# A change to a kernel

A Trainium2 kernel in raw Bass. Each change is traced through the code before it is run; then its result is given, and at the end why.

## The inputs

From the reference program:

~~~python
kernel_name = 'mk_xattn_ffn_d2_seqx_r8_b5cb1b'
~~~

The reference program's inputs, by name, type and shape:

~~~text
x: float32 [4, 512, 128]
ctx_1024: float32 [4, 77, 128]
mask_Bx1xSxS2_ik1: int32 [4, 1, 512, 77]
L0_xattn_W_q: float32 [128, 128]
L0_xattn_b_q: float32 [128]
L0_xattn_W_k: float32 [128, 128]
L0_xattn_b_k: float32 [128]
L0_xattn_W_v: float32 [128, 128]
L0_xattn_b_v: float32 [128]
L0_xattn_W_o: float32 [128, 128]
L0_xattn_b_o: float32 [128]
L0_ffn_ln1_g: float32 [128]
L0_ffn_ln1_b: float32 [128]
L0_ffn_ln2_g: float32 [128]
L0_ffn_ln2_b: float32 [128]
L0_ffn_wq: float32 [128, 128]
L0_ffn_bq: float32 [128]
L0_ffn_wk: float32 [128, 128]
L0_ffn_bk: float32 [128]
L0_ffn_wv: float32 [128, 128]
L0_ffn_bv: float32 [128]
L0_ffn_wo: float32 [128, 128]
L0_ffn_bo: float32 [128]
L0_ffn_gate_w: float32 [128, 8]
L0_ffn_gate_b: float32 [8]
L0_ffn_w1: float32 [8, 128, 512]
L0_ffn_b1: float32 [8, 512]
L0_ffn_w2: float32 [8, 512, 128]
L0_ffn_b2: float32 [8, 128]
L1_xattn_Wq: float32 [128, 128]
L1_xattn_bq: float32 [128]
L1_xattn_Wkv: float32 [128, 256]
L1_xattn_bkv: float32 [256]
L1_xattn_Wo: float32 [128, 128]
L1_xattn_bo: float32 [128]
L1_ffn_w_router: float32 [128]
L1_ffn_W1: float32 [128, 512]
L1_ffn_b1: float32 [512]
L1_ffn_W2: float32 [512, 128]
L1_ffn_b2: float32 [128]
~~~

## The kernel

This version passes the check below. Parts that the changes do not touch are left out, as marked.

~~~python
from contextlib import ExitStack
import concourse.bass as bass
from concourse import mybir
F32 = mybir.dt.float32
BF16 = mybir.dt.bfloat16
I32 = mybir.dt.int32
ALU = mybir.AluOpType
ACT = mybir.ActivationFunctionType
AX = mybir.AxisListType
B, S, D, SC = 4, 512, 128, 77
H = 16
DK = D // H
P = 128
NT = S // P
G, HG = 4, 4
NE, F = 8, 512
NF = F // P
TOPK = S // 2
EPS = 1e-5
PROD = 9 * DK
ALIBI = 6
CORNER = S - (S - SC) - 1
BIG = 2.0 ** 60
QSCALE = DK ** -0.5
MAXROW = P - 3
SCP = 96
W_NAMES = ["q0", "k0", "v0", "o0", "q1", "k1", "v1", "o1", "q2", "k2", "v2", "o2"]
C_NAMES = ["bq0", "bk0", "bq1", "bk1", "bq2", "bk2", "g1", "c1", "g2", "c2"]
R_NAMES = ["bv0", "bo0", "bv1", "bo1", "bv2", "bo2", "fb2", "router"]
RING = 3
NPROBS = [8, 4]
LEAD = 8
KINDS = {
    "load": (None, [("sp", 2.0)], []),
    "ctx": ("act_took", [("pe", 0.2), ("act", 0.3)], ["load"]),
    "mask": ("act_took", [("dve", 0.4), ("pe", 0.4), ("act", 0.5)], ["load"]),
    "z": ("act_took", [("pe", 0.9), ("act", 0.5)], ["norm"]),
    "q": ("act_took", [("pe", 1.0), ("act", 0.5)], ["z"]),
    "k": ("act_took", [("pe", 1.0), ("act", 0.5)], ["z"]),
    "rows": ("act_took", [("pe", 0.5), ("act", 0.5), ("dma", 2.5)], ["parts"]),
    "o": ("act_took", [("pe", 0.9), ("act", 0.5)], ["heads"]),
    "hot": ("act_took", [("pe", 0.5), ("act", 0.5)], ["logit"]),
    "ctxkv": ("dve_took", [("pe", 0.4), ("dve", 0.4)], ["ctx"]),
    "v": ("dve_took", [("pe", 0.9), ("dve", 0.9)], ["z"]),
    "heads": ("dve_took", [("pe", 0.9), ("dve", 0.5)], ["strips"]),
    "attn": ("dve_took", [("pe", 0.9), ("dve", 0.6)], ["o"]),
    "logit": ("dve_took", [("pe", 0.4), ("dve", 1.0)], ["z"]),
    "bias": ("dve_took", [("pe", 0.4), ("dve", 0.6)], ["hot"]),
    "rank": ("dve_took", [("pe", 0.9), ("dve", 6.0)], ["score"]),
    "max": ("max_taken", [("pe", 0.25), ("dve", 0.6)], ["split", "ctxsplit"]),
    "exp": ("probs", [("pe", 0.25), ("act", 0.48)], ["rows"]),
    "up": ("mid", [("pe", 0.9), ("act", 0.6)], ["z"]),
    "fup": ("mid", [("pe", 0.9), ("act", 0.6)], ["z"]),
    "split": (None, [("dve", 2.2), ("dma", 8.0)], ["q", "k"]),
    "ctxsplit": (None, [("dve", 0.8), ("dma", 8.0)], ["ctxkv"]),
    "parts": (None, [("dve", 0.6)], ["max"]),
    "pv": (None, [("pe", 0.8)], ["exp"]),
    "strips": (None, [("act", 0.5)], ["pv"]),
    "stats": (None, [("dve", 1.9), ("pool", 1.0)], ["attn", "acc", "load", "norm"]),
    "norm": (None, [("dve", 0.9)], ["stats"]),
    "residual": (None, [("pool", 1.0)], []),
    "base": (None, [("dve", 0.6)], []),
    "down": (None, [("pe", 0.9)], ["up", "fup"]),
    "acc": (None, [("dve", 1.0)], ["down"]),
    "score": (None, [("dve", 2.0), ("act", 1.5)], ["norm"]),
    "sum": (None, [("dve", 1.2)], ["down", "score"]),
    "out": (None, [("dve", 1.1)], ["sum"]),
}
USES_RING = {k for k, kind in KINDS.items() if kind[0]}
class Step:
    def __init__(self, st, kind, a=0, x=0):
        self.st, self.kind, self.a, self.x = st, kind, a, x
        self.n, self.bank, self.freed = 0, None, None
def attention_steps(st, a):
    steps, groups = [], G
    per = HG * NT if a == 1 else NT
    exps = HG * NT if a == 1 else HG
    emitted = 0
    def add(kind, x=0):
        steps.append(Step(st, kind, a, x))
    def take(n):
        nonlocal emitted
        for _ in range(n):
            if emitted < groups * per:
                add("max", emitted)
            emitted += 1
            if a == 1:
                if emitted % per == 0 and emitted <= groups * per:
                    add("parts", emitted // per - 1)
                if emitted % per == 3 and per < emitted < (groups + 1) * per:
                    add("rows", emitted // per - 1)
    if a == 1:
        take(per + LEAD)
    else:
        take(groups * per)
        add("parts")
        add("rows")
    total = groups * exps
    for e in range(total + 12):
        if e < total:
            add("exp", e)
            if a == 1:
                take(1)
        if e >= 5 and (e - 5) % HG == 0 and (e - 5) // HG < total // HG:
            k = (e - 5) // HG
            add("pv", k)
            if (k + 1) % (exps // HG) == 0:
                add("strips", (k + 1) // (exps // HG) - 1)
        if e >= exps + 4 and (e - exps - 4) % exps == 3 and (e - exps - 4) // exps < groups:
            add("heads", (e - exps - 4) // exps)
    have = {s.x for s in steps if s.kind == "heads"}
    for g in range(groups):
        if g not in have:
            add("heads", g)
    add("o")
    add("attn")
    return steps
def stream_steps(st):
    steps = []
    def add(kind, a=0, x=0):
        steps.append(Step(st, kind, a, x))
    if st == 0:
        add("load")
        add("ctx")
        add("mask")
        add("ctxkv")
        add("stats", 0)
        add("ctxsplit")
        add("norm", 0)
        add("residual", 0)
        add("z", 0)
        add("q", 0)
        add("split", 0, 0)
        steps += attention_steps(0, 0)
        add("stats", 1)
        add("norm", 1)
        add("stats", 2)
        add("residual", 1)
        add("norm", 2)
        add("z", 1)
        add("q", 1)
        add("k", 1)
        add("v", 1)
        add("split", 1, 0)
        add("split", 1, 1)
        steps += attention_steps(0, 1)
    else:
        add("load")
        add("stats", 0)
        add("base")
        add("norm", 0)
        add("z", 0)
        add("ctx")
        add("logit")
        add("up", 0, (0, 0))
        add("up", 0, (0, 1))
        add("hot")
        add("ctxkv")
        add("bias")
        add("ctxsplit")
        tiles = [(e, f) for e in range(NE) for f in range(NF)]
        for n, (e, f) in enumerate(tiles):
            if n + 2 < len(tiles):
                add("up", 0, tiles[n + 2])
            add("down", 0, (e, f))
            if f == NF - 1:
                add("acc", 0, e)
        add("stats", 1)
        add("residual", 2)
        add("norm", 1)
        add("z", 2)
        add("q", 2)
        add("split", 2, 0)
        steps += attention_steps(1, 2)
        add("stats", 2)
        add("norm", 2)
        add("z", 3)
        add("score")
        add("fup", 0, 0)
        add("fup", 0, 1)
        add("rank")
        for f in range(NF):
            if f + 2 < NF:
                add("fup", 0, f + 2)
            add("down", 1, (0, f))
        add("sum")
        add("out")
    seen = {}
    for s in steps:
        key = KINDS[s.kind][0] or s.kind
        s.n = seen.get(key, 0)
        seen[key] = s.n + 1
    ring = [s for s in steps if s.kind in USES_RING]
    for u, s in enumerate(ring):
        s.bank = u % RING
        if u >= RING:
            before = ring[u - RING]
            s.freed = (KINDS[before.kind][0], before.n + 1)
        else:
            before = [b for v, b in enumerate(ring) if v % RING == s.bank][-1]
            s.freed = (KINDS[before.kind][0], 0)
    return steps, seen
STEPS, TOTAL = zip(*[stream_steps(st) for st in range(2)])
def merged():
    free = {}
    done = [{}, {}]
    bank_free = [{}, {}]
    at, order = [0, 0], []
    starts = {}
    def start(q):
        ready = [done[q.st].get(k, 0.0) for k in KINDS[q.kind][2]]
        if q.kind == "exp" and q.a == 1:
            ready = [starts.get(("rows", q.x // (HG * NT)), 0.0)]
        if q.bank is not None:
            ready.append(bank_free[q.st].get(q.bank, 0.0))
        engine = KINDS[q.kind][1][0][0]
        return max([free.get(engine, 0.0)] + ready)
    while any(at[st] < len(STEPS[st]) for st in range(2)):
        ways = [(start(STEPS[st][at[st]]), at[st] / len(STEPS[st]), st) for st in range(2) if at[st] < len(STEPS[st])]
        when, _, st = min(ways)
        q = STEPS[st][at[st]]
        at[st] += 1
        order.append(q)
        for engine, us in KINDS[q.kind][1]:
            when = when if engine == "dma" else max(when, free.get(engine, 0.0))
            when += us
            if engine != "dma":
                free[engine] = when
        done[st][q.kind] = when
        if q.kind == "rows" and q.a == 1:
            starts["rows", q.x] = when
        if q.bank is not None:
            bank_free[st][q.bank] = when
    return order
def find(st, kind, a=None, x=None):
    return next(s for s in STEPS[st] if s.kind == kind and a in (None, s.a) and x in (None, s.x))
def build(nc, t):
    ctx = ExitStack()
    def sb(name, shape, dt=F32):
        return ctx.enter_context(nc.sbuf_tensor(name, shape, dt))
    def bank(name):
        return ctx.enter_context(nc.psum_tensor(name, [P, 512], F32))
    def sem(name):
        return ctx.enter_context(nc.semaphore(name))
    with ctx:
        w_sb = sb("w_sb", [P, len(W_NAMES), D])
        W = {n: w_sb[:, k, :] for k, n in enumerate(W_NAMES)}
        c_sb = sb("c_sb", [P, len(C_NAMES)])
        C = {n: c_sb[:, k:k + 1] for k, n in enumerate(C_NAMES)}
        qbias = sb("qbias", [P, 3])
        r_sb = sb("r_sb", [P, len(R_NAMES), D])
        R = {n: r_sb[:, k, :] for k, n in enumerate(R_NAMES)}
        gate_w = sb("gate_w", [P, NE])
        gate_b = sb("gate_b", [P, NE])
        w1 = sb("w1", [P, NE, F])
        b1 = sb("b1", [P, NE, NF])
        w2 = sb("w2", [P, NE, NF, D])
        b2 = sb("b2", [NE, D])
        fw1 = sb("fw1", [P, F])
        fb1 = sb("fb1", [P, NF])
        fw2 = sb("fw2", [P, NF, D])
        ident = sb("ident", [P, P])
        identb = sb("identb", [P, P], BF16)
        eye4 = sb("eye4", [SC, HG, SC], BF16)
        lower = sb("lower", [P, P])
        falling = sb("falling", [P, NE])
        halfneg = sb("halfneg", [P, NT])
        slopes = sb("slopes", [SC, 3, H, SC], BF16)
        corner = sb("corner", [SC, P], BF16)
        x0 = sb("x0", [P, NT, D])
        x1 = sb("x1", [P, NT, D])
        u1 = sb("u1", [P, NT, D])
        y = sb("y", [P, NT, D])
        x2 = sb("x2", [P, NT, D])
        x3 = sb("x3", [P, NT, D])
        mask_in = sb("mask_in", [P, NT, SC], I32)
        mask_neg = sb("mask_neg", [P, NT, SC], BF16)
        maskT = sb("maskT", [SCP, S], BF16)
        logit = sb("logit", [P, NT, NE])
        top = sb("top", [P, NT])
        hot = sb("hot", [P, NT, NE])
        pick = sb("pick", [P, NT, NE])
        hotT = sb("hotT", [NE, S])
        score = sb("score", [P, NT])
        junk = sb("junk", [P, S])
        counts = sb("counts", [P, NT, 3])
        rank = sb("rank", [P, NT])
        esig = sb("esig", [P, NT])
        weight = sb("weight", [P, NT])
        kp = sb("kp", [P, 3, S], BF16)
        qst01 = sb("qst01", [P, H, S], BF16)
        qst = [qst01, qst01, sb("qst2", [P, H, S], BF16)]
        kst = [sb("kst0", [P, H, SCP], BF16), sb("kst1", [P, H, S], BF16), sb("kst2", [P, H, SCP], BF16)]
        vx = [sb("vx0", [SCP, 1, H, 32]), sb("vx1", [P, NT, H, 32]), sb("vx2", [SCP, 1, H, 32])]
        class Stream:
            def __init__(self, st):
                def own(name, shape, dt=F32):
                    return sb(f"{name}_{st}", shape, dt)
                self.z = own("z", [P, NT, D])
                self.zT = own("zT", [P, S])
                self.res = own("res", [P, NT, D])
                self.stats = own("stats", [P, NT, 6])
                self.meanvar = own("meanvar", [P, NT, 2])
                self.vareps = own("vareps", [P, NT])
                self.rstd = own("rstd", [P, NT])
                self.lin = own("lin", [P, S])
                self.rest = own("rest", [P, S])
                self.qp = own("qp", [P, 3, S], BF16)
                self.ctx_in = own("ctx_in", [SC, D])
                self.ctxT = own("ctxT", [P, SC])
                self.kc = own("kc", [P, SC])
                self.kcr = own("kcr", [P, SC])
                self.kcp = own("kcp", [P, 3, SC], BF16)
                self.negmax = own("negmax", [P, NT, H])
                self.negrest = own("negrest", [P, NT, H])
                self.negp = own("negp", [P, NT, 3, H], BF16)
                self.mT = own("mT", [3 * H, S], BF16)
                self.probs = own("probs", [P, NPROBS[st], S])
                self.strips = self.lin
                self.rden = own("rden", [P, NT, HG])
                self.ring = [bank(f"ring{st}_{k}") for k in range(RING)]
                self.acc = bank(f"acc{st}")
        streams = [Stream(0), Stream(1)]
        mid = streams[1].probs
        counted = {
            "sync": "x_loaded ctx_loaded mask_loaded kctx_filled q_filled k_filled rows_filled stored",
            "tensor": "for_act for_dve max_scores scores for_mid pv_done down_done",
            "scalar": "act_took probs mid strips_ready sig_ready",
            "vector": "dve_took max_taken mask_num var_ready z_ready split_done kctx_parts kctx_lin max_parts "
                      "base_ready acc_done score_ready weight_ready summed out_ready",
            "gpsimd": "rstd_ready res_ready",
        }
        batch_counts = [{
            "x_loaded": 16 * (1 - st), "ctx_loaded": 16, "mask_loaded": 16 * (1 - st), "kctx_filled": 16 * 9,
            "stored": 16 * st, "q_filled": 16 * 9 * (2 - st), "k_filled": 16 * 9 * (1 - st),
            "rows_filled": 16 * sum(q.kind == "rows" for q in STEPS[st]),
            "for_act": TOTAL[st]["act_took"], "for_dve": TOTAL[st]["dve_took"], "max_scores": TOTAL[st]["max_taken"],
            "scores": TOTAL[st]["probs"], "for_mid": TOTAL[st].get("mid", 0), "pv_done": TOTAL[st]["pv"],
            "down_done": TOTAL[st].get("down", 0), "strips_ready": G * (2 - st), "sig_ready": st,
            "mask_num": 1 - st, "var_ready": 3, "z_ready": 3, "split_done": TOTAL[st]["split"], "kctx_parts": 1,
            "kctx_lin": 1, "max_parts": TOTAL[st]["parts"], "base_ready": st, "acc_done": NE * st,
            "score_ready": st, "weight_ready": st, "summed": st, "out_ready": st,
            "rstd_ready": 3, "res_ready": TOTAL[st]["residual"],
            "act_took": TOTAL[st]["act_took"], "dve_took": TOTAL[st]["dve_took"], "max_taken": TOTAL[st]["max_taken"],
            "probs": TOTAL[st]["probs"], "mid": TOTAL[st].get("mid", 0),
        } for st in range(2)]
        signals = [{n: sem(f"{n}_{st}") for names in counted.values() for n in names.split()} for st in range(2)]
        sig0, sig1 = signals
        per_batch = {signals[st][n]: count for st in range(2) for n, count in batch_counts[st].items()}
        consts, consts2, ones, ones1, cleared, cleared1, padded, pool_chain, qbias_ready, dma_order = (
            sem(n) for n in ("consts", "consts2", "ones", "ones1", "cleared", "cleared1", "padded", "pool_chain",
                             "qbias_ready", "dma_order"))
        chains = [sem(f"dve_chain{k}") for k in range(3)]
        def start_at_one(eng, name):
            for st in range(2):
                for n in counted[name].split():
                    eng.sem_inc(signals[st][n], 1)
        def counter(eng):
            def at(semaphore, b, count):
                per = per_batch[semaphore]
                if isinstance(b, int):
                    return per * b + (1 + count)
                value = eng.alloc_register()
                eng.reg_add(value, eng.to_reg(per * b), 1 + count)
                return value
            return at
        def run(eng, body):
            for q in STEPS[0]:
                body(0, q, 0)
            with eng.Fori(0, B - 1) as j:
                for q in merged():
                    body(j + 1 if q.st == 0 else j, q, 1)
            for q in STEPS[1]:
                body(B - 1, q, 2)
        N_CONST, N_CONST2 = 7, 16
        block = ctx.enter_context(nc.Block())
        @block.sync
        def _(sp):
            start_at_one(sp, "sync")
            def constants():
                for dst, name in [(ident, "ident"), (halfneg, "halfneg"), (c_sb, "c"), (w_sb, "w"),
                                  (identb, "identb"), (eye4, "eye4")]:
                    sp.dma_start(dst[:], t[name]).then_inc(consts, 16)
                sp.dma_start(r_sb[:], t["r"].partition_broadcast(P)).then_inc(consts, 16)
                sp.wait_ge(cleared, 3)
                sp.dma_start(kst[0][MAXROW:P, :, 0:SC], t["kones"][:, :, 0:SC]).then_inc(ones, 16)
            def constants_of_later_steps():
                sp.wait_ge(cleared1, 3)
                sp.dma_start(kst[1][MAXROW:P], t["kones"]).then_inc(ones1, 16)
                sp.dma_start(kst[2][PROD:PROD + ALIBI, :, 0:SC], t["kalibi"]).then_inc(consts2, 16)
                sp.dma_start(kst[2][MAXROW:P, :, 0:SC], t["kones"][:, :, 0:SC]).then_inc(consts2, 16)
                sp.dma_start(qst[2][PROD:PROD + ALIBI], t["qalibi"]).then_inc(consts2, 16)
                sp.dma_start(gate_b[:], t["gate_b"].partition_broadcast(P)).then_inc(consts2, 16)
                for dst, name in [(slopes, "slopes"), (corner, "corner"), (fb1, "fb1"), (b1, "b1"), (b2, "b2"),
                                  (gate_w, "gate_w"), (lower, "lower"), (falling, "falling"), (w1, "w1"), (w2, "w2"),
                                  (fw1, "fw1"), (fw2, "fw2")]:
                    sp.dma_start(dst[:], t[name]).then_inc(consts2, 16)
            def spread(dst, parts, width, filled, is_query):
                for i3 in range(3):
                    for j3 in range(3):
                        row = (i3 * 3 + j3) * DK
                        to = dst[row:row + DK, :, 0:width]
                        sp.dma_start(to.rearrange("d h t -> d (h t)") if width == S else to,
                                     parts[:, i3 if is_query else j3, :]).then_inc(filled, 16)
            at = counter(sp)
            def body(b, q, section):
                st, v, sig = q.st, streams[q.st], signals[q.st]
                if q.kind == "load":
                    took = at(sig["for_act"], b, 0)
                    if st == 0:
                        masked, added = at(sig["mask_num"], b, 0), at(sig["res_ready"], b, 0)
                        sp.wait_ge(sig["mask_num"], masked)
                        sp.wait_ge(sig["res_ready"], added)
                    sp.wait_ge(sig["for_act"], took)
                    sp.sem_inc(dma_order, 1)
                    if st == 0:
                        sp.dma_start(x0[:], t["x"][bass.ds(b, 1)].rearrange("o (t p) d -> p (o t) d", p=P))\
                            .then_inc(sig0["x_loaded"], 16)
                    sp.dma_start(v.ctx_in[:], t["ctx"][bass.ds(b, 1)].rearrange("o k d -> (o k) d"))\
                        .then_inc(sig["ctx_loaded"], 16)
                    if st == 0:
                        sp.dma_start(mask_in[:], t["mask"][bass.ds(b, 1)].rearrange("o e (t p) k -> p (o e t) k", p=P))\
                            .then_inc(sig0["mask_loaded"], 16)
                    if section == 0:
                        constants()
                elif q.kind == "ctxsplit":
                    sp.wait_ge(sig["kctx_parts"], at(sig["kctx_parts"], b, 1))
                    spread(kst[2 * st], v.kcp, SC, sig["kctx_filled"], False)
                elif q.kind == "split":
# ... lines 430 to 432 left out
                    else:
                        spread(kst[1], kp, S, sig["k_filled"], False)
                elif q.kind == "rows":
                    nh, h0 = (HG, q.x * HG) if q.a == 1 else (H, 0)
                    sp.wait_ge(sig["act_took"], at(sig["act_took"], b, q.n + 1))
                    sp.dma_start(qst[q.a][MAXROW:P, h0:h0 + nh].rearrange("p h t -> p (h t)"),
                                 v.mT[0:3 * nh, :]).then_inc(sig["rows_filled"], 16)
                    if section == 0 and q.a == 0:
                        constants_of_later_steps()
                elif q.kind == "out":
# ... lines 443 to 449 left out
        def _(pool):
# ... lines 451 to 458 left out
            def body(b, q, section):
# ... lines 460 to 464 left out
                elif q.kind == "residual":
# ... lines 466 to 475 left out
                    nc.gpsimd.tensor_tensor(v.res[:], x[:], R[f"bo{q.a}"].unsqueeze(1).to_broadcast([P, NT, D]),
                                            ALU.add)\
                        .then_inc(sig["res_ready"], 1)
                    if section == 0 and q.a == 0:
                        pool.wait_ge(sig0["res_ready"], 1 + 1)
                        for k, clear in enumerate((kst[1][P // 2:P], kst[2][:], qst[2][P // 2:P])):
                            if k:
                                pool.wait_ge(cleared1, k)
# ... lines 484 to 487 left out
        def _(act):
# ... lines 489 to 493 left out
            def body(b, q, _):
                st, v, sig = q.st, streams[q.st], signals[q.st]
                if KINDS[q.kind][0] == "act_took":
                    src = v.ring[q.bank]
                    src_b = src[:, 0:256].bitcast(BF16)
# ... lines 499 to 501 left out
                    elif q.kind == "mask":
                        ins = nc.scalar.activation(maskT[0:SC], src_b[0:SC, :], ACT.Copy)
                    elif q.kind == "z" and (st, q.a) in ((0, 1), (1, 0)):
                        g, c = ("g1", "c1") if st == 0 else ("g2", "c2")
                        ins = nc.scalar.activation(v.zT[:], src[:], ACT.Identity, bias=C[c], scale=C[g])
                    elif q.kind in ("z", "o"):
                        ins = nc.scalar.activation(v.zT[:], src[:], ACT.Copy)
                    elif q.kind in ("q", "k"):
# ... lines 510 to 513 left out
                        else:
                            ins = nc.scalar.activation(v.lin[:], src[:], ACT.Identity, bias=C["bk1"])
                    elif q.kind == "rows":
                        nh = HG if q.a == 1 else H
                        rows = find(st, "parts", q.a, q.x).n
                        act.wait_ge(sig["rows_filled"], at(sig["rows_filled"], b, 16 * rows))
                        ins = nc.scalar.activation(v.mT[0:3 * nh, :], src_b[0:3 * nh, :], ACT.Copy)
                    elif q.kind == "hot":
                        ins = nc.scalar.activation(hotT[:], src[0:NE, :], ACT.Copy)
                    ins.then_inc(sig["act_took"], 1)
                elif q.kind == "exp":
                    rows = P if q.a == 1 else SCP
                    act.wait_ge(sig["scores"], at(sig["scores"], b, q.n + 1))
                    act.wait_ge(sig["pv_done"], at(sig["pv_done"], b, max(q.n - NPROBS[st] + HG, 0) // HG))
                    nc.scalar.activation(v.probs[0:rows, q.n % NPROBS[st]], v.ring[q.bank][0:rows, :], ACT.Exp)\
                        .then_inc(sig["probs"], 1)
                elif q.kind == "strips":
                    groups = G * (q.a if st == 0 else 0) + q.x
                    last = find(st, "pv", q.a, (q.x + 1) * (NT if q.a == 1 else 1) - 1)
                    act.wait_ge(sig["pv_done"], at(sig["pv_done"], b, last.n + 1))
                    before = [s for s in STEPS[st] if s.kind == "heads"]
                    act.wait_ge(sig["for_dve"], at(sig["for_dve"], b, before[groups - 1].n + 1 if groups else 0))
                    nc.scalar.activation(v.strips[:], v.acc[:], ACT.Copy).then_inc(sig["strips_ready"], 1)
                elif q.kind == "up":
                    act.wait_ge(sig["for_mid"], at(sig["for_mid"], b, q.n + 1))
                    act.wait_ge(sig1["down_done"], at(sig1["down_done"], b, max(q.n - NF + 1, 0)))
                    e, f = q.x
                    nc.scalar.activation(mid[:, f], v.ring[q.bank][:], ACT.Relu, bias=b1[:, e, f:f + 1])\
                        .then_inc(sig["mid"], 1)
                elif q.kind == "fup":
                    act.wait_ge(sig["for_mid"], at(sig["for_mid"], b, q.n + 1))
                    nc.scalar.activation(mid[:, q.x], v.ring[q.bank][:], ACT.Gelu_apprx_tanh, bias=fb1[:, q.x:q.x + 1])\
# ... lines 546 to 551 left out
        def _(pe):
# ... lines 553 to 557 left out
            def transposes(dst, src, eye):
                for k in range(NT):
                    ins = nc.tensor.transpose(dst[:, k * P:(k + 1) * P], src(k), eye)
                return ins
            at = counter(pe)
            def body(b, q, section):
                st, v, sig = q.st, streams[q.st], signals[q.st]
                if st == 1 and not waited[0]:
                    waited[0] = True
                    pe.wait_ge(consts2, 16 * N_CONST2)
# ... lines 568 to 580 left out
                elif q.kind == "mask":
                    pe.wait_ge(sig0["mask_num"], at(sig0["mask_num"], b, 1))
                    transposes(dst_b[0:SC], lambda k: mask_neg[:, k, :], identb[:]).then_inc(sig["for_act"], 1)
                elif q.kind == "z":
                    norm = [[0, 2], [0, None, 1, 2]][st][a]
                    pe.wait_ge(sig["z_ready"], at(sig["z_ready"], b, norm + 1))
                    transposes(dst, lambda k: v.z[:, k, :], ident[:]).then_inc(sig["for_act"], 1)
                elif q.kind in ("q", "k"):
                    pe.wait_ge(sig["act_took"], at(sig["act_took"], b, find(st, "z", a).n + 1))
                    nc.tensor.matmul(dst[:], W[f"{q.kind}{a}"], v.zT[:], start=True, stop=True)\
                        .then_inc(sig["for_act"], 1)
                elif q.kind == "v":
# ... lines 593 to 595 left out
                    ins.then_inc(sig["for_dve"], 1)
                elif q.kind == "max":
                    if section == 0 and x == 0:
                        pe.wait_ge([ones, ones1][a], 16)
                    if x == 0:
# ... lines 601 to 607 left out
                    else:
# ... lines 609 to 621 left out
                        for c in range(HG):
                            h = g * HG + c
                            ins = nc.tensor.matmul(dst[:, c * SC:(c + 1) * SC], qst[a][0:MAXROW, h, k * P:(k + 1) * P],
                                                   kst[a][0:MAXROW, h, 0:SC], start=first and c == 0, stop=True,
                                                   skip_group_check=True)
                    ins.then_inc(sig["max_scores"], 1)
                elif q.kind == "rows":
                    nh = HG if a == 1 else H
                    pe.wait_ge(sig["max_parts"], at(sig["max_parts"], b, find(st, "parts", a, x).n + 1))
                    for k in range(NT):
                        cols = v.negp[:, k].rearrange("p a h -> p (a h)")
                        for r0 in range(0, 3 * nh, 32):
                            r1 = min(3 * nh, r0 + 32)
                            ins = nc.tensor.transpose(dst_b[r0:r1, k * P:(k + 1) * P], cols[:, r0:r1], identb[:])
                    ins.then_inc(sig["for_act"], 1)
                elif q.kind == "exp":
                    if a == 1:
                        g, k, c = x // (HG * NT), x % (HG * NT) // HG, x % HG
# ... lines 640 to 657 left out
                    ins.then_inc(sig["scores"], 1)
                elif q.kind == "pv":
                    pe.wait_ge(sig["probs"], at(sig["probs"], b, HG * (q.n + 1)))
                    g, k = divmod(x, NT) if a == 1 else (x, 0)
# ... lines 662 to 669 left out
                    for c in range(HG):
                        ins = nc.tensor.matmul(v.acc[32 * c:32 * c + 32, :], vx[a][:, k, g * HG + c, :],
                                               v.probs[0:m, (HG * q.n + c) % NPROBS[st], :], start=k == 0,
                                               stop=(k == NT - 1 or a != 1))
                    ins.then_inc(sig["pv_done"], 1)
                elif q.kind == "heads":
                    pe.wait_ge(sig["strips_ready"], at(sig["strips_ready"], b, G * (a if st == 0 else 0) + x + 1))
                    transposes(dst, lambda k: v.strips[:, k * P:(k + 1) * P], ident[:])\
                        .then_inc(sig["for_dve"], 1)
                elif q.kind == "o":
                    pe.wait_ge(sig["dve_took"], at(sig["dve_took"], b, find(st, "heads", a, G - 1).n + 1))
                    transposes(dst, lambda k: v.z[:, k, :], ident[:]).then_inc(sig["for_act"], 1)
                elif q.kind == "attn":
                    pe.wait_ge(sig["act_took"], at(sig["act_took"], b, find(st, "o", a).n + 1))
# ... lines 684 to 693 left out
                elif q.kind == "hot":
                    pe.wait_ge(sig1["dve_took"], at(sig1["dve_took"], b, find(1, "logit").n + 1))
                    transposes(dst[0:NE], lambda k: hot[:, k, :], ident[:]).then_inc(sig1["for_act"], 1)
                elif q.kind == "bias":
                    pe.wait_ge(sig1["act_took"], at(sig1["act_took"], b, find(1, "hot").n + 1))
# ... lines 699 to 701 left out
                    ins.then_inc(sig1["for_dve"], 1)
                elif q.kind in ("up", "fup"):
                    if q.kind == "up":
                        e, f = x
                        weights = w1[:, e, f * P:(f + 1) * P]
# ... lines 707 to 710 left out
                    nc.tensor.matmul(dst[:], weights, v.zT[:], start=True, stop=True).then_inc(sig1["for_mid"], 1)
                elif q.kind == "down":
                    e, f = x
                    pe.wait_ge(sig1["mid"], at(sig1["mid"], b, q.n + 1))
                    if f == 0:
                        if a == 0 and e == 0:
                            pe.wait_ge(sig1["summed"], at(sig1["summed"], b, 0))
                        elif a == 0:
# ... lines 719 to 722 left out
                    for k in range(NT):
                        ins = nc.tensor.matmul(v.acc[:, k * P:(k + 1) * P], mid[:, f, k * P:(k + 1) * P], weights,
                                               start=(f == 0 and k == 0), stop=(f == NF - 1), skip_group_check=True)
                    ins.then_inc(sig1["down_done"], 1)
                elif q.kind == "rank":
                    pe.wait_ge(sig1["score_ready"], at(sig1["score_ready"], b, 1))
                    transposes(dst, lambda k: score[:, k:k + 1].to_broadcast([P, P]), ident[:])\
                        .then_inc(sig1["for_dve"], 1)
            run(pe, body)
        @block.vector
        def _(dve):
# ... lines 734 to 745 left out
            LINKS = 91
            at = counter(dve)
            def body(b, q, section):
                st, v, sig = q.st, streams[q.st], signals[q.st]
                if st == 1 and not waited[0]:
                    waited[0] = True
                    dve.wait_ge(consts2, 16 * N_CONST2)
                def link(ins):
                    links[section] += 1
                    ins.then_inc(chains[section], 1)
                    turn = (b - 1 if st == 0 else b) if section == 1 else 0
                    dve.wait_ge(chains[section], LINKS * turn + links[section])
                def split(parts, src, rest):
                    link(nc.vector.tensor_copy(parts(0), src))
                    link(nc.vector.tensor_tensor(rest, src, parts(0), ALU.subtract))
                    link(nc.vector.tensor_copy(parts(1), rest))
                    return nc.vector.tensor_tensor(parts(2), rest, parts(1), ALU.subtract)
                a, x = q.a, q.x
                src = v.ring[q.bank] if q.bank is not None else None
                if KINDS[q.kind][0] == "dve_took":
                    dve.wait_ge(sig["for_dve"], at(sig["for_dve"], b, q.n + 1))
                if q.kind == "mask":
# ... lines 768 to 779 left out
                elif q.kind == "ctxsplit":
                    dve.wait_ge(sig["kctx_lin"], at(sig["kctx_lin"], b, 1))
                    dve.wait_ge(sig["kctx_filled"], at(sig["kctx_filled"], b, 0))
                    split(lambda p3: v.kcp[:, p3], v.kc[:], v.kcr[:]).then_inc(sig["kctx_parts"], 1)
                elif q.kind == "stats":
                    xin = [[x0, x1, u1], [y, x2, x3]][st][a]
# ... lines 786 to 813 left out
                elif q.kind == "split":
# ... lines 815 to 820 left out
                    parts = v.qp if x == 0 else kp
                    split(lambda p3: parts[:, p3, :], v.lin[:], v.rest[:]).then_inc(sig["split_done"], 1)
                elif q.kind == "v":
                    for k in range(NT):
# ... lines 825 to 827 left out
                    ins.then_inc(sig["dve_took"], 1)
                elif q.kind == "max":
                    dve.wait_ge(sig["max_scores"], at(sig["max_scores"], b, q.n + 1))
                    if a == 1:
                        h, k = divmod(x, NT)
                        if x % (HG * NT) == 0:
                            dve.wait_ge(sig["max_parts"], at(sig["max_parts"], b, find(st, "parts", 1, h // HG).n))
                        nc.vector.tensor_reduce(v.negmax[:, k, h % HG:h % HG + 1], src[:], AX.X, ALU.max,
                                                negate=True).then_inc(sig["max_taken"], 1)
                    else:
# ... lines 838 to 840 left out
                        nc.vector.tensor_reduce(v.negmax[:, k, g * HG:(g + 1) * HG],
                                                src[:, 0:HG * SC].rearrange("p (h k) -> p h k", k=SC),
                                                AX.X, ALU.max, negate=True).then_inc(sig["max_taken"], 1)
                elif q.kind == "parts":
                    nh = HG if a == 1 else H
                    last = find(st, "max", a, (HG * NT * (x + 1) if a == 1 else G * NT) - 1)
                    dve.wait_ge(sig["max_taken"], at(sig["max_taken"], b, last.n + 1))
                    before = [s for s in STEPS[st] if s.kind == "rows"]
                    dve.wait_ge(sig["for_act"], at(sig["for_act"], b, before[q.n - 1].n + 1 if q.n else 0))
                    parts = v.negp[:].rearrange("p k a h -> p k (a h)")[:, :, 0:3 * nh]\
                        .rearrange("p k (a h) -> p k a h", a=3)
                    split(lambda p3: parts[:, :, p3, :], v.negmax[:, :, 0:nh], v.negrest[:, :, 0:nh])\
                        .then_inc(sig["max_parts"], 1)
                elif q.kind == "heads":
                    dve.wait_ge(sig["dve_took"], at(sig["dve_took"], b, q.n))
                    view = src[:].rearrange("p (t c j) -> p t c j", t=NT, j=32)
# ... lines 857 to 861 left out
                elif q.kind == "attn":
                    dve.wait_ge(sig["res_ready"], at(sig["res_ready"], b, find(st, "residual", a).n + 1))
                    dst = [x1, y, x3][a]
                    if st == 0 and section:
                        dve.wait_ge(sig1["base_ready"], at(sig1["base_ready"], b - 1, 1))
                        dve.wait_ge(sig1["z_ready"], at(sig1["z_ready"], b - 1, 1))
# ... lines 868 to 874 left out
                elif q.kind == "logit":
                    link(nc.vector.tensor_tensor(logit[:], src[:, 0:NT * NE].rearrange("p (t e) -> p t e", e=NE),
                                                 gate_b[:].unsqueeze(1).to_broadcast([P, NT, NE]), ALU.add))
                    link(nc.vector.tensor_reduce(top[:], logit[:], AX.X, ALU.max))
                    link(nc.vector.tensor_tensor(pick[:], logit[:], top[:].unsqueeze(2).to_broadcast([P, NT, NE]),
                                                 ALU.is_equal))
                    link(nc.vector.tensor_tensor(pick[:], pick[:],
                                                 falling[:].unsqueeze(1).to_broadcast([P, NT, NE]), ALU.mult))
                    link(nc.vector.tensor_reduce(top[:], pick[:], AX.X, ALU.max))
                    nc.vector.tensor_tensor(hot[:], falling[:].unsqueeze(1).to_broadcast([P, NT, NE]),
                                            top[:].unsqueeze(2).to_broadcast([P, NT, NE]), ALU.is_equal)\
                        .then_inc(sig1["dve_took"], 1)
                elif q.kind == "bias":
                    dve.wait_ge(sig1["base_ready"], at(sig1["base_ready"], b, 1))
                    nc.vector.tensor_tensor(x2[:], x2[:], src[:].rearrange("p (t d) -> p t d", d=D), ALU.add)\
                        .then_inc(sig1["dve_took"], 1)
                elif q.kind == "acc":
                    dve.wait_ge(sig1["down_done"], at(sig1["down_done"], b, NF * (x + 1)))
                    if x:
# ... lines 894 to 896 left out
                    for k in range(NT):
                        ins = nc.vector.scalar_tensor_tensor(
                            out=x2[:, k, :], in0=v.acc[:, k * P:(k + 1) * P], scalar=hot[:, k, x:x + 1],
                            in1=x2[:, k, :], op0=ALU.mult, op1=ALU.add)
                    ins.then_inc(sig1["acc_done"], 1)
# ... lines 902 to 923 left out
                elif q.kind == "sum":
# ... lines 925 to 933 left out
                    nc.vector.tensor_tensor(junk[:].rearrange("p (t d) -> p t d", d=D),
                                            v.acc[:].rearrange("p (t d) -> p t d", d=D),
                                            R["fb2"].unsqueeze(1).to_broadcast([P, NT, D]), ALU.add)\
                        .then_inc(sig1["summed"], 1)
# ... lines 938 to 947 left out
def shape_constants():
    import numpy as np
    bf = np.dtype("bfloat16")
    def parts(a):
        out, rest = [], a.astype(np.float32)
        for _ in range(3):
            p = rest.astype(bf)
            out.append(p)
            rest = rest - p.astype(np.float32)
        return out
    slope = np.array([2.0 ** (-8.0 * (h + 1) / H) for h in range(H)], np.float32)
    eye = np.eye(SC, dtype=np.float32)
# ... lines 960 to 964 left out
    return {
# ... lines 966 to 972 left out
        "falling": np.tile(np.arange(NE, 0, -1).astype(np.float32), (P, 1)),
# ... lines 974 to 978 left out
def kernel(**inputs):
# ... lines 980 to 1007 left out
    tensors = {k: nc.dram_tensor(f"in_{k}", v.shape, mybir.dt.from_np(v.dtype), kind="ExternalInput").ap()
               for k, v in arrays.items()}
    tensors["out"] = nc.dram_tensor("out_dram", (B, S, D), F32, kind="ExternalOutput").ap()
    build(nc, tensors)
    result = run_bass_kernel_spmd(nc, [{f"in_{k}": v for k, v in arrays.items()}], core_ids=[0])
    return result.results[0]["out_dram"]
~~~

## The check

Each version is built for the chip and then run in the instruction-level simulator with its race detector on. The run must end, and the outputs must be finite and agree with the reference within bounds. A version can fail by a data race, a semaphore race, a deadlock, NaN or inf, wrong values, a read of memory that it has not written, or a refusal by the build. The simulator fills memory that was never written with NaN and refuses most reads of bytes that still belong to an earlier tile.

## Change 1, to the kernel above

~~~diff
--- before.py
+++ after.py
@@ -28,7 +28,7 @@
 C_NAMES = ["bq0", "bk0", "bq1", "bk1", "bq2", "bk2", "g1", "c1", "g2", "c2"]
 R_NAMES = ["bv0", "bo0", "bv1", "bo1", "bv2", "bo2", "fb2", "router"]
 RING = 3
-NPROBS = [8, 4]
+NPROBS = [6, 6]
 LEAD = 8
 KINDS = {
     "load": (None, [("sp", 2.0)], []),
@@ -66,6 +66,8 @@
     "sum": (None, [("dve", 1.2)], ["down", "score"]),
     "out": (None, [("dve", 1.1)], ["sum"]),
 }
+HOP = 0.1
+BIAS = [30.0, 30.0]
 USES_RING = {k for k, kind in KINDS.items() if kind[0]}
 class Step:
     def __init__(self, st, kind, a=0, x=0):
@@ -205,30 +207,33 @@
     free = {}
     done = [{}, {}]
     bank_free = [{}, {}]
-    at, order = [0, 0], []
-    starts = {}
+    taken, order = [0, 0], []
     def start(q):
-        ready = [done[q.st].get(k, 0.0) for k in KINDS[q.kind][2]]
-        if q.kind == "exp" and q.a == 1:
-            ready = [starts.get(("rows", q.x // (HG * NT)), 0.0)]
+        seen = done[q.st]
+        ready = [seen[k][-1] for k in KINDS[q.kind][2] if k in seen]
+        if q.kind == "exp":
+            ready = [seen["rows"][-1 if q.a != 1 else (0 if q.st else 1) + q.x // (HG * NT)]]
+        elif q.kind == "pv":
+            ready = [seen["exp"][HG * (q.n + 1) - 1]]
+        elif q.kind == "down":
+            ready = [(seen["up"] + seen.get("fup", []))[q.n]]
+            if q.x[1] == 0 and q.x[0]:
+                ready.append(seen["acc"][q.x[0] - 1])
         if q.bank is not None:
             ready.append(bank_free[q.st].get(q.bank, 0.0))
-        engine = KINDS[q.kind][1][0][0]
-        return max([free.get(engine, 0.0)] + ready)
-    while any(at[st] < len(STEPS[st]) for st in range(2)):
-        ways = [(start(STEPS[st][at[st]]), at[st] / len(STEPS[st]), st) for st in range(2) if at[st] < len(STEPS[st])]
-        when, _, st = min(ways)
-        q = STEPS[st][at[st]]
-        at[st] += 1
+        return max([free.get(KINDS[q.kind][1][0][0], 0.0)] + [r + HOP for r in ready])
+    while any(taken[st] < len(STEPS[st]) for st in range(2)):
+        ways = [(start(q), BIAS[st] * taken[st] / len(STEPS[st]), st, q) for st in range(2)
+                for q in STEPS[st][taken[st]:taken[st] + 1]]
+        when, _, st, q = min(ways, key=lambda way: (way[0] + way[1], way[2]))
+        taken[st] += 1
         order.append(q)
-        for engine, us in KINDS[q.kind][1]:
-            when = when if engine == "dma" else max(when, free.get(engine, 0.0))
+        for k, (engine, us) in enumerate(KINDS[q.kind][1]):
+            when = when if engine == "dma" else max(when + HOP * (k > 0), free.get(engine, 0.0))
             when += us
             if engine != "dma":
                 free[engine] = when
-        done[st][q.kind] = when
-        if q.kind == "rows" and q.a == 1:
-            starts["rows", q.x] = when
+        done[st].setdefault(q.kind, []).append(when)
         if q.bank is not None:
             bank_free[st][q.bank] = when
     return order
~~~

### Trace

1. Hunks in order.
 - `NPROBS = [6, 6]` replaces `[8, 4]`. It alters the shape of `probs_0` and `probs_1`, the aliased `mid`, the slot index in `exp` and `pv`, and the wait on `pv_done` in `exp`.
 - `HOP` and `BIAS` are new Python constants, read only in `merged()`.
 - In `merged()`, `done` becomes a dict of lists, `at` becomes `taken`, `starts` goes away, and the choice key becomes start plus `BIAS` times fraction. This touches only the interleaving of the two streams inside the `Fori` body. No semaphore, bank or shape is named there.

2. Space. One slot is S * 4 = 2048 bytes per partition. Stream 0 goes from 8 to 6 slots, minus 4096 bytes. Stream 1 goes from 4 to 6, plus 4096. The sum is unchanged. PSUM stays at 2 * (3 + 1) = 8 banks.

3. Does the wait still protect a slot with 6, which is not a multiple of HG = 4? The lines are `max(q.n - NPROBS[st] + HG, 0) // HG` and slot `q.n % NPROBS[st]`.
 - n = 0..5: max(n-2, 0)//4 = 0, first use in the batch.
 - n = 6, slot 0: last used by exp 0, read by pv 0. The wait is (4)//4 = 1, so pv 0 is done.
 - n = 9, slot 3: last used by exp 3, pv 0. 7//4 = 1 suffices.
 - n = 10, slot 4: last used by exp 4, pv 1. 8//4 = 2 holds.
 - n = 79, slot 1: last used by exp 73, pv 18. 77//4 = 19 covers pv 0..18.
 In general the need is (n-6)//4 + 1 = (n-2)//4, exactly the wait.

4. Does the reader agree? `pv` reads `(HG * q.n + c) % NPROBS[st]`. For q.n = 1: exps 4..7, slots 4, 5, 0, 1. The writers used the same values. It waits `probs` at `HG * (q.n + 1)` = 8. For a = 1 in stream 0 exp numbering starts at 16 and pv numbering at 4, so HG * 4 = 16 still lines up.

5. Batch boundary: 80 % 6 = 2 and 16 % 6 = 4, so slots restart out of phase. Exp 0 of batch b writes slot 0, last used by exp 78 of the previous batch in stream 0. The wait is `at(pv_done, b, 0)` = 20*b + 1, which counts all pvs of previous batches. Exps 1..5 wait for the same value. No slot is overwritten early.

6. Aliasing with `mid`. `up` and `fup` write `mid[:, f]`, f = 0..3, inside 6 slots. `up` waits `down_done` at `max(q.n - NF + 1, 0)`; NF is a literal separation, not NPROBS. Could exps of attention 2 overwrite a mid still being read? `acc` waits `down_done` at NF*(x+1), then stats, norm, z, q and split precede the scores, so all 32 downs are complete. `fup` follows pv through strips, heads, attn, norm, `z_ready` and `act_took`. Slots 4 and 5 are written by exp only.

7. Never-written rows: exp writes rows 0:96 for a != 1. Slots 4 and 5 of stream 1 are new, but each pv reads only slots that its own four exps wrote. The value of `m` is in left-out lines, yet it is the same for slots 0..3 and for 4 and 5.

8. Does 6 create a forward dependency? pv k is added after exp 4k+5. Exp n needs pv (n-2)//4 - 1; for n = 6 that is pv 0, added after exp 5; for n = 10, pv 1, added after exp 9. The dependency now always points backward. Under the old value 4 in stream 1, exp 4 waited for pv 0, which stands after exp 5, so the change removes such a case.

9. Lookups in `merged()`.
 - `seen["rows"]` for a = 1: index 1 + x//16. Rows 0 appears at emitted 19, before exp 0 of that attention. Rows 1 appears at emitted 35; `take` gives 25+e, so e = 10, before exp 16. Rows 3 appears at 67, e = 42, before exp 48.
 - `seen["exp"][HG*(q.n+1)-1]`: pv k comes after exp 4k+5, so 4k+3 exists.
 - `(up + fup)[q.n]`: down n comes after up n+2; down 32 finds fup 0 at index 32.
 - `seen["acc"][e-1]` exists by e's first down, since acc follows f = 3. For a = 1, `q.x[0]` is 0 and the lookup is skipped.
 No KeyError or IndexError.

10. What relies on the interleaving? All five engines call `run` with the same `merged()`, and per-stream order is kept. `link` counts section 1 in merged order and its total does not depend on it; `LINKS = 91` still holds. Each link waits immediately after its own increment.

11. Cross-stream wait: DVE `attn` of stream 0 waits `base_ready` and `z_ready` of stream 1, batch b-1. Base and norm 0 of stream 1 must come earlier in the order, else DVE blocks itself. First picks: stream 0 load at 0; then ctx costs 2.1 + 30/N0, roughly 2.2, against stream 1 load at 2.0 + 0. Stream 1 load is taken and ends at 4.0. Its stats cost about 4.3, and base and norm follow within some microseconds. Stream 0 attn needs two 8 us split stages and sixteen exps first. The order holds.

12. Remaining forward dependency: in attentions 0 and 2, strips 1 is added at e = 9 but waits `for_dve` of heads 0, added at e = 11. Strips 2 (e = 13) waits for heads 1 (e = 15). While ACT sits in strips 1, PE must pass exp 10, exp 11 and reach heads 0. Bank of exp 10 is freed by exp 7, exp 11 by exp 8, heads 0 by exp 9, all before strips 1 on ACT. Within the stream it is just enough.

13. Can steps of the other stream in that window close a cycle? A cycle needs PE to wait for an ACT result issued after strips 1: for example up n together with down n, or four ring steps starting with an exp. After strips is chosen, exp 10 and exp 11 start at PE-free time with only one or two steps' bias added, at most about 0.4 us, and heads starts about 0.6 us after strips starts. That leaves space for about one or two foreign PE steps unless the stream is far ahead in fraction. The stream in this phase has just sat through an 8 us DMA, so its fraction tends to lag and the bias favours it. A full hand simulation is not possible on the page, but a cycle looks unlikely.

14. Cross-stream buffers: `y` is guarded by step 11's waits; ring, acc, lin, probs and res are per stream; `kp`, `qst01` belong to stream 0 and `junk` to stream 1. Semaphores, not order, protect them. Left-out DVE and PE lines are not judged.

15. Weighing: no fault is found. The riskiest new access is exp 6 writing slot 0, closed by the `pv_done` wait in step 3, and at the batch edge by step 5. The residual risk is a deadlock through the strips and heads window of step 13 under the new order. The forecast is a pass.

Verdict before the run: it passes the check (chance of passing: 80 in 100).

### Result

The version deadlocked.

~~~text
DeadlockException: Deadlock detected!
simulate(): machine quiescent with 7 timeline(s) still parked — deadlock:
  Core 0: ACT waits for PE, PE waits for ACT.
  The program has branches, so an instruction said to be still to come may never run.
  Core 0: ACT is stuck at I-1662 (Activation, kernel.py:541): for_dve_1 (Sem146) is 5 and must be >= 6. PE I-2864 (Matmult, kernel.py:696) adds 1 on each pass of its loop, and PE is stuck in that loop at I-4559; 17 more instructions would add to it.
  Core 0: PE is stuck at I-4559 (RegisterAlu, just before kernel.py:640): probs_0 (Sem116) is 137 and must be >= 138. ACT I-879 (Activation, kernel.py:533) adds 1 on each pass of its loop, and ACT is stuck in that loop at I-1662; 79 more instructions would add to it.
  Core 0: DVE is stuck at I-6884 (RegisterAlu, just before kernel.py:862): for_dve_1 (Sem146) is 5 and must be >= 6. PE I-2864 (Matmult, kernel.py:696) adds 1 on each pass of its loop, and PE is stuck in that loop at I-4559; 17 more instructions would add to it.
  Core 0: SP is stuck at I-296 (DMACopy, kernel.py:443): act_took_0 (Sem115) is 27 and must be >= 28. ACT I-772 (Activation, kernel.py:506) adds 1 on each pass of its loop, and ACT is stuck in that loop at I-1662; 13 more instructions would add to it.
  Core 0: PL is stuck at I-433 (TensorTensor, kernel.py:468): var_ready_1 (Sem160) is 3 and must be >= 4. DVE I-5887 (TensorScalarPtr, kernel.py:809) adds 1 on each pass of its loop, and DVE is stuck in that loop at I-6884; 5 more instructions would add to it.
~~~

## Trying a fix

Steps 12 and 13 named this window. ACT's wait for `for_dve_1` >= 6 is strips 2 waiting for heads 1; PE's `probs_0` >= 138 is stream 0's exp number 56, freeing rows 3's bank. `BIAS` and `HOP` reordered them. Heads must precede the next strips.

~~~diff
--- before.py
+++ after.py
@@ -109,5 +109,5 @@
             if (k + 1) % (exps // HG) == 0:
                 add("strips", (k + 1) // (exps // HG) - 1)
-        if e >= exps + 4 and (e - exps - 4) % exps == 3 and (e - exps - 4) // exps < groups:
+        if e >= exps + 4 and (e - exps - 4) % exps == (3 if a == 1 else 0) and (e - exps - 4) // exps < groups:
             add("heads", (e - exps - 4) // exps)
     have = {s.x for s in steps if s.kind == "heads"}
~~~

In attentions 0 and 2 heads now follow exps 8, 12, 16 and 20, while strips 1 to 3 come at e = 9, 13 and 17, so each strips waits only backward. Attention 1 already had that order. Step totals, links and space stay the same; ring banks are recomputed from the list. The remaining risk is a cross-stream ordering assumption in left-out lines, or another fault hidden by the deadlock; neither shows in the printed code. Chance of passing: 88 in 100.

The patched version passed the check.

The run confirms that the deadlock is gone in the simulator; the patched version was not run on a chip. The patch cures the fault and keeps all of change 1. It gives up slack: three instead of six exps stand between `strips` 0 and `heads` 0. The forecast's "heads now follow exps 8, 12, 16 and 20" is false for 16 and 20: those attentions have exps 0 to 15, so these are loop trips.

## Why change 1 failed

Both streams share one in-order instruction list per engine. A wait whose increment stands later in its own stream's list is safe only while nothing that the increment must wait for, directly or through other engines, needs what the waiting engine has yet to issue.

`merged()` does not price the wait of `strips` on `heads`; before the change only its order protected it, and the new start times, `HOP` and `BIAS` together gave another order. In it PE reaches `rows` 3 of stream 0 before `heads` 1 of stream 1 and waits there for exp 40 of attention 1 (number 56 of the stream), which ACT has yet to issue behind `strips` 2.

A chip would hang too: the code's waits form a cycle, and the Trainium skill's page "Debugging Trainium Hangs" names unsatisfiable semaphore waits as a cause.

The trace in hindsight. Step 12 found the right kind of forward wait and named `strips` 2 with `heads` 1. Step 13 even described "four ring steps starting with an exp", which is what happened. It then dismissed the cycle on estimates, for the pair `strips` 1 and `heads` 0.

Its estimate of "about one or two foreign PE steps" was false: in the run exps 40 and 41, pv 9, exp 42 and `rows` 3 of stream 0, five PE steps, lay between `strips` 2 and `heads` 1 of stream 1. Its claim that the "fraction tends to lag and the bias favours it" was false for this window. Stream 0 has 232 steps, with 198 before `rows` 3, so its bias is 25.60. Stream 1 has 152 steps, with 130 before `heads` 1, giving 25.66. The two were nearly tied, with stream 1 slightly ahead, so the bias gave no protection. The conclusion that "a cycle looks unlikely" was false too.

The table would also have shown that `"strips"` lists only `["pv"]` as ready. The starting kernel holds the same forward wait; the patched version removes it. Steps 3 and 8 on the `NPROBS` waits stand.

To carry over. When a change reorders two interleaved instruction streams, list every wait whose increment stands later in its own stream's list. Treat each as a possible deadlock until it is shown that nothing the increment must wait for, in either stream, depends on what the waiting engine issues after the wait.
